# Software-pipelining the graph-convolution block: the first weight product, y0 and the h1 split run one unit ahead, and the adjacency product on u two units ahead

A Trainium2 kernel in raw Bass, reviewed for correctness before it was run.

## The reference

~~~python
import numpy as np
import jax
import jax.numpy as jnp
def _softmax(x, axis=-1):
    return jax.nn.softmax(x, axis=axis)
def _gelu(x):
    return jax.nn.gelu(x, approximate=True)
def _silu(x):
    return jax.nn.silu(x)
def _sigmoid(x):
    return jax.nn.sigmoid(x)
def _layernorm(x, axis=-1, eps=1e-05):
    m = jnp.mean(x, axis=axis, keepdims=True)
    v = jnp.var(x, axis=axis, keepdims=True)
    return (x - m) / jnp.sqrt(v + eps)
def _scatter_add(tgt, idx, src, axis=0):
    return tgt.at[idx].add(src)
def _segment_sum(src, seg, n):
    return jax.ops.segment_sum(src, seg, n)
kernel_name = 'mk_adj_preln_d2_adj_r2_2acc98'
def setup_inputs(seed: int=0):
    np.random.seed(seed)
    _w = jnp.asarray
    def _rec_inputs():
        import jax
        import jax.numpy as jnp
        _gk = jax.random.key(seed)
        x = -0.000125 + 0.9999 * jax.random.normal(jax.random.fold_in(_gk, 1), (32, 256, 128), jnp.float32)
        _a = jax.random.bernoulli(jax.random.fold_in(_gk, 2), 0.015625, (256, 256))
        _a = jnp.logical_or(_a, jnp.swapaxes(_a, -1, -2))
        _a = jnp.logical_or(_a, jnp.eye(256, dtype=bool))
        _af = _a.astype(jnp.float32)
        _af = _af * jax.random.uniform(jax.random.fold_in(_gk, 3), (256, 256), jnp.float32, 0.05, 0.000488281)
        adj = _af
        return (x, adj)
    x, adj = _rec_inputs()
    def _L0_gnn_setup():
        import jax, jax.numpy as jnp
        import numpy as np
        B, T, D, H = (64, 1024, 128, 128)
        MAX_SKIP = 4
        def _lstm_last(Wih, Whh, bih, bhh, xs):
            N, _, Hd = xs.shape
            bias = bih + bhh
            def step(carry, x_t):
                h, c = carry
                g = x_t @ Wih.T + h @ Whh.T + bias
                i, f, gg, o = jnp.split(g, 4, axis=-1)
                c = jax.nn.sigmoid(f) * c + jax.nn.sigmoid(i) * jnp.tanh(gg)
                h = jax.nn.sigmoid(o) * jnp.tanh(c)
                return ((h, c), None)
            init = (jnp.zeros((N, Hd), xs.dtype), jnp.zeros((N, Hd), xs.dtype))
            (h_last, _), _ = jax.lax.scan(step, init, jnp.swapaxes(xs, 0, 1))
            return h_last
        key = jax.random.key(seed)
        ks = jax.random.split(key, 8)
        s = 0.05
        x = jax.random.normal(ks[0], (B, T, D), jnp.float32)
        adj = jax.random.uniform(ks[1], (T, T), jnp.float32) / T
        Wg0 = jax.random.normal(ks[2], (D, H), jnp.float32) * s
        bg0 = jnp.zeros((H,), jnp.float32)
        Wg1 = jax.random.normal(ks[3], (H, H), jnp.float32) * s
        bg1 = jnp.zeros((H,), jnp.float32)
        Wih = jax.random.normal(ks[4], (MAX_SKIP, 4 * H, H), jnp.float32) * s
        Whh = jax.random.normal(ks[5], (MAX_SKIP, 4 * H, H), jnp.float32) * s
        bih = jax.random.normal(ks[6], (MAX_SKIP, 4 * H), jnp.float32) * s
        bhh = jax.random.normal(ks[7], (MAX_SKIP, 4 * H), jnp.float32) * s
        return dict(x=x, adj=adj, Wg0=Wg0, bg0=bg0, Wg1=Wg1, bg1=bg1, Wih=Wih, Whh=Whh, bih=bih, bhh=bhh)
    _L0_gnn_all = _L0_gnn_setup()
    _L0_gnn_in = {k: v for k, v in _L0_gnn_all.items() if k in ('Wg0', 'bg0', 'Wg1', 'bg1', 'Wih', 'Whh', 'bih', 'bhh')}
    del _L0_gnn_all
    def _L1_gnn_setup():
        import jax, jax.numpy as jnp
        import numpy as np
        EPS_LN = 1e-05
        def _layernorm(x, g, b):
            mu = x.mean(-1, keepdims=True)
            var = ((x - mu) ** 2).mean(-1, keepdims=True)
            return (x - mu) / jnp.sqrt(var + EPS_LN) * g + b
        key = jax.random.key(seed)
        B, N, D, H = (4, 1024, 128, 4)
        hid = int(D * 2.0)
        ks = jax.random.split(key, 12)
        x = jax.random.normal(ks[0], (B, N, D), jnp.float32)
        Au = jax.random.uniform(ks[1], (N, N)) < 0.004
        A = jnp.logical_or(Au, Au.T)
        A = A.at[jnp.arange(N), jnp.arange(N)].set(False)
        Af = A.astype(jnp.float32)
        deg = Af.sum(axis=1)
        L = jnp.diag(deg) - Af
        adjacency = Af + jnp.eye(N, dtype=jnp.float32)
        s = lambda k, sh, f: jax.random.normal(k, sh, jnp.float32) * f
        sc = 1.0 / np.sqrt(D)
        Wc = s(ks[2], (D, D), sc)
        bc = jnp.zeros((D,), jnp.float32)
        Wq = s(ks[3], (D, D), sc)
        Wk = s(ks[4], (D, D), sc)
        Wv = s(ks[5], (D, D), sc)
        Wo = s(ks[6], (D, D), sc)
        bo = jnp.zeros((D,), jnp.float32)
        W1 = s(ks[7], (D, hid), sc)
        b1 = jnp.zeros((hid,), jnp.float32)
        W2 = s(ks[8], (hid, D), 1.0 / np.sqrt(hid))
        b2 = jnp.zeros((D,), jnp.float32)
        g1 = jnp.ones((D,), jnp.float32)
        be1 = jnp.zeros((D,), jnp.float32)
        g2 = jnp.ones((D,), jnp.float32)
        be2 = jnp.zeros((D,), jnp.float32)
        g3 = jnp.ones((D,), jnp.float32)
        be3 = jnp.zeros((D,), jnp.float32)
        return dict(x=x, L=L, adjacency=adjacency, Wc=Wc, bc=bc, g1=g1, be1=be1, Wq=Wq, Wk=Wk, Wv=Wv, Wo=Wo, bo=bo, g2=g2, be2=be2, W1=W1, b1=b1, W2=W2, b2=b2, g3=g3, be3=be3)
    _L1_gnn_all = _L1_gnn_setup()
    _L1_gnn_in = {k: v for k, v in _L1_gnn_all.items() if k in ('Wc', 'bc', 'g1', 'be1', 'Wq', 'Wk', 'Wv', 'Wo', 'bo', 'g2', 'be2', 'W1', 'b1', 'W2', 'b2', 'g3', 'be3')}
    del _L1_gnn_all
    return {'x': x, 'adj': adj, 'L0_gnn_Wg0': _L0_gnn_in['Wg0'], 'L0_gnn_bg0': _L0_gnn_in['bg0'], 'L0_gnn_Wg1': _L0_gnn_in['Wg1'], 'L0_gnn_bg1': _L0_gnn_in['bg1'], 'L0_gnn_Wih': _L0_gnn_in['Wih'], 'L0_gnn_Whh': _L0_gnn_in['Whh'], 'L0_gnn_bih': _L0_gnn_in['bih'], 'L0_gnn_bhh': _L0_gnn_in['bhh'], 'L1_gnn_Wc': _L1_gnn_in['Wc'], 'L1_gnn_bc': _L1_gnn_in['bc'], 'L1_gnn_g1': _L1_gnn_in['g1'], 'L1_gnn_be1': _L1_gnn_in['be1'], 'L1_gnn_Wq': _L1_gnn_in['Wq'], 'L1_gnn_Wk': _L1_gnn_in['Wk'], 'L1_gnn_Wv': _L1_gnn_in['Wv'], 'L1_gnn_Wo': _L1_gnn_in['Wo'], 'L1_gnn_bo': _L1_gnn_in['bo'], 'L1_gnn_g2': _L1_gnn_in['g2'], 'L1_gnn_be2': _L1_gnn_in['be2'], 'L1_gnn_W1': _L1_gnn_in['W1'], 'L1_gnn_b1': _L1_gnn_in['b1'], 'L1_gnn_W2': _L1_gnn_in['W2'], 'L1_gnn_b2': _L1_gnn_in['b2'], 'L1_gnn_g3': _L1_gnn_in['g3'], 'L1_gnn_be3': _L1_gnn_in['be3']}
def reference(x, adj, L0_gnn_Wg0, L0_gnn_bg0, L0_gnn_Wg1, L0_gnn_bg1, L0_gnn_Wih, L0_gnn_Whh, L0_gnn_bih, L0_gnn_bhh, L1_gnn_Wc, L1_gnn_bc, L1_gnn_g1, L1_gnn_be1, L1_gnn_Wq, L1_gnn_Wk, L1_gnn_Wv, L1_gnn_Wo, L1_gnn_bo, L1_gnn_g2, L1_gnn_be2, L1_gnn_W1, L1_gnn_b1, L1_gnn_W2, L1_gnn_b2, L1_gnn_g3, L1_gnn_be3):
    import jax
    import jax.numpy as jnp
    def _L0_gnn_ref(x, adj, Wg0, bg0, Wg1, bg1, Wih, Whh, bih, bhh):
        import jax, jax.numpy as jnp
        import numpy as np
        B, T, D, H = (64, 1024, 128, 128)
        MAX_SKIP = 4
        def _lstm_last(Wih, Whh, bih, bhh, xs):
            N, _, Hd = xs.shape
            bias = bih + bhh
            def step(carry, x_t):
                h, c = carry
                g = x_t @ Wih.T + h @ Whh.T + bias
                i, f, gg, o = jnp.split(g, 4, axis=-1)
                c = jax.nn.sigmoid(f) * c + jax.nn.sigmoid(i) * jnp.tanh(gg)
                h = jax.nn.sigmoid(o) * jnp.tanh(c)
                return ((h, c), None)
            init = (jnp.zeros((N, Hd), xs.dtype), jnp.zeros((N, Hd), xs.dtype))
            (h_last, _), _ = jax.lax.scan(step, init, jnp.swapaxes(xs, 0, 1))
            return h_last
        h = jax.nn.relu(jnp.einsum('ts,bsh->bth', adj, x @ Wg0 + bg0))
        h = jax.nn.relu(jnp.einsum('ts,bsh->bth', adj, h @ Wg1 + bg1))
        Bv, Tv, Hd = h.shape
        for p in range(1, MAX_SKIP + 1):
            nw = Tv // p
            wins = h[:, :nw * p, :].reshape(Bv * nw, p, Hd)
            last = _lstm_last(Wih[p - 1], Whh[p - 1], bih[p - 1], bhh[p - 1], wins)
            idx = jnp.arange(nw) * p + (p - 1)
            h = h.at[:, idx, :].set(last.reshape(Bv, nw, Hd))
        return h
    def _L1_gnn_ref(x, L, adjacency, Wc, bc, g1, be1, Wq, Wk, Wv, Wo, bo, g2, be2, W1, b1, W2, b2, g3, be3):
        import jax, jax.numpy as jnp
        import numpy as np
        EPS_LN = 1e-05
        def _layernorm(x, g, b):
            mu = x.mean(-1, keepdims=True)
            var = ((x - mu) ** 2).mean(-1, keepdims=True)
            return (x - mu) / jnp.sqrt(var + EPS_LN) * g + b
        B, N, D = x.shape
        H = 4
        hd = D // H
        eig = jnp.linalg.eigvalsh(L)
        lam_max = eig[-1] + 1e-08
        L_norm = 2.0 * L / lam_max - jnp.eye(N, dtype=L.dtype)
        xp = jnp.einsum('mn,bnf->bmf', L_norm, x)
        h = xp @ Wc + bc
        h = _layernorm(h, g1, be1)
        h = jax.nn.relu(h)
        x1 = h + x
        q = (x1 @ Wq).reshape(B, N, H, hd).transpose(0, 2, 1, 3)
        k = (x1 @ Wk).reshape(B, N, H, hd).transpose(0, 2, 1, 3)
        v = (x1 @ Wv).reshape(B, N, H, hd).transpose(0, 2, 1, 3)
        scores = jnp.einsum('bhnd,bhmd->bhnm', q, k) / np.sqrt(hd).astype(np.float32)
        scores = jnp.where(adjacency[None, None] > 0, scores, jnp.float32(-1000000000.0))
        attn = jax.nn.softmax(scores, axis=-1)
        o = jnp.einsum('bhnm,bhmd->bhnd', attn, v)
        o = o.transpose(0, 2, 1, 3).reshape(B, N, D)
        o = o @ Wo + bo
        x2 = _layernorm(x1 + o, g2, be2)
        m = jax.nn.gelu(x2 @ W1 + b1, approximate=False) @ W2 + b2
        return _layernorm(x2 + m, g3, be3)
    h = jnp.maximum(_layernorm(x, axis=-1), 0.0)
    x = x + _L0_gnn_ref(h, adj, L0_gnn_Wg0, L0_gnn_bg0, L0_gnn_Wg1, L0_gnn_bg1, L0_gnn_Wih, L0_gnn_Whh, L0_gnn_bih, L0_gnn_bhh)
    h = jnp.maximum(_layernorm(x, axis=-1), 0.0)
    x = x + _L1_gnn_ref(h, adj, adj, L1_gnn_Wc, L1_gnn_bc, L1_gnn_g1, L1_gnn_be1, L1_gnn_Wq, L1_gnn_Wk, L1_gnn_Wv, L1_gnn_Wo, L1_gnn_bo, L1_gnn_g2, L1_gnn_be2, L1_gnn_W1, L1_gnn_b1, L1_gnn_W2, L1_gnn_b2, L1_gnn_g3, L1_gnn_be3)
    return x
_drawn_inputs = setup_inputs
def setup_inputs(seed=0):
    import zlib
    import numpy as np
    out = dict(_drawn_inputs(seed))
    spreads = {'L0_gnn_bg0': (0.0, 0.8),
     'L0_gnn_bg1': (0.0, 0.8),
     'L1_gnn_bc': (0.0, 0.1),
     'L1_gnn_g1': (1.0, 0.2),
     'L1_gnn_be1': (0.0, 0.1),
     'L1_gnn_bo': (0.0, 0.1),
     'L1_gnn_g2': (1.0, 0.2),
     'L1_gnn_be2': (0.0, 0.1),
     'L1_gnn_b1': (0.0, 0.1),
     'L1_gnn_b2': (0.0, 0.1),
     'L1_gnn_g3': (1.0, 0.2),
     'L1_gnn_be3': (0.0, 0.1)}
    factors = {'L0_gnn_Wg0': 8.0,
     'L0_gnn_Wg1': 8.0,
     'L0_gnn_Wih': 8.0,
     'L0_gnn_Whh': 8.0,
     'L0_gnn_bih': 2.825,
     'L0_gnn_bhh': 2.929}
    for name, (base, spread) in spreads.items():
        noise = np.random.default_rng([zlib.crc32(name.encode()), seed]).standard_normal(out[name].shape)
        drawn = base * np.exp(spread * noise) if base else spread * noise
        out[name] = jnp.asarray(drawn.astype(out[name].dtype))
    for name, factor in factors.items():
        out[name] = (out[name] * factor).astype(out[name].dtype)
    return out
~~~

## The kernel before

This version passed the check below.

Parts that the change does not touch are left out, as marked.

~~~python
from contextlib import ExitStack
import concourse.bass as bass
from concourse import mybir
F32 = mybir.dt.float32
F32R = mybir.dt.float32r
BF16 = mybir.dt.bfloat16
F16 = mybir.dt.float16
ALU = mybir.AluOpType
ACT = mybir.ActivationFunctionType
AX = mybir.AxisListType
RMAX = bass.bass_isa.ReduceOp.max
P = 128
NB, T, D = 32, 256, 128
TILES = NB * T // P
UB = 2
UT = UB * T // P
UW = UB * T
UNITS = NB // UB
CHUNK = 8
EPS = 1e-5
SQUARINGS = 16
MAX_SKIP = 4
HS = T + 2
HEADS, HD = 4, 32
HID = 256
SCALE = HD ** -0.5
MASKED = -(2.0 ** 100)
I, F, G, O = range(4)
LANE_B = 8
LANES = 2
LSTM_TURNS = NB // (LANE_B * LANES)
# ... lines 32 to 38 left out
STEPS = lane_steps()
# ... lines 40 to 56 left out
def build(nc, d, out):
    with ExitStack() as top:
        def sem(name):
            return top.enter_context(nc.semaphore(name))
        def count(name, per=1):
            return Count(sem(name), per)
        def sb(name, shape, dt=F32, ctx=top):
            return ctx.enter_context(nc.sbuf_tensor(name, shape, dt))
        ps = top.enter_context(nc.psum_tensor("ps", [P, 8, 512], F32))
        X = sb("X", [P, TILES, D])
        adj_sb = sb("adj_sb", [P, 2, T])
        adjT = sb("adjT", [P, 2, T])
        LT = sb("LT", [P, 2, T])
# ... lines 70 to 142 left out
        WX = sb("WX", [P, 2, MAX_SKIP, 4 * D], F32R, lstm_ctx)
        WH = sb("WH", [P, 2, MAX_SKIP, 4 * D], F32R, lstm_ctx)
        bias = sb("bias", [P, MAX_SKIP * 4], F32, lstm_ctx)
        S = sb("S", [P, 2, T], F32, lstm_ctx)
        M = sb("M", [P, 2, T], F32, lstm_ctx)
# ... lines 148 to 155 left out
        PS_TR, PS_SQ = 6, 7
        EARLY = TILES // CHUNK + 1
        LATE = SQUARINGS - EARLY
# ... lines 159 to 186 left out
        with ExitStack() as ctx:
# ... lines 188 to 216 left out
            h1_lo = count("h1_lo")
            a1_mm = count("a1_mm")
            a1_hi = count("a1_hi")
            a1_lo = count("a1_lo")
            g_split = sem("g_split")
            w1_mm = count("w1_mm")
            y1_out = count("y1_out")
            hi_made = count("hi_made")
            lo_made = count("lo_made")
            split = sem("split")
            w_hi = sem("w_hi")
            W_PARTS = 4
            part = MAX_SKIP * 4 * D * 2 // W_PARTS
            def w_part(k, n):
                W = (WX, WH)[n // 2]
                return W[:, k, :, :].rearrange("p a b -> p (a b)")[:, n % 2 * part:(n % 2 + 1) * part]
            def w_raw_part(n):
                return W_raw[:, n // 2, n % 2 * part:(n % 2 + 1) * part]
            PS_A0, PS_W0, PS_A1, PS_W1 = 1, 2, 3, 4
            with nc.Block() as block:
                @block.sync
                def _(sp):
                    sp.dma_start(adj_sb[:], d["adj"]).then_inc(consts_loaded, 16)
                    sp.dma_start(adjT[:], d["adjT"]).then_inc(consts_loaded, 16)
                    for c in range(TILES // CHUNK):
                        tiles = slice(c * CHUNK, (c + 1) * CHUNK)
                        sp.dma_start(X[:, tiles, :], d["x"][:, tiles, :]).then_inc(x_loaded[c], 16)
                        if c == 0:
                            sp.dma_start(Wg[:], d["Wg"]).then_inc(consts_loaded, 16)
                            sp.dma_start(bg0[:], d["bg0"].to_broadcast([P, D])).then_inc(consts_loaded, 16)
                            sp.dma_start(cols[:], d["cols"]).then_inc(consts_loaded, 16)
                    sp.dma_start(W_raw[:, 0, :], d["Wih"]).then_inc(weights_loaded, 16)
                    sp.dma_start(W_raw[:, 1, :], d["Whh"]).then_inc(weights_loaded, 16)
                    sp.dma_start(bias_raw[:], d["lstm_b"]).then_inc(weights_loaded, 16)
                    sp.dma_start(rows[:], d["rows"].unsqueeze(0).broadcast_to([P, 9, D])).then_inc(weights_loaded, 16)
                    for W, n in ((Wc, "Wc"), (Wq, "Wq"), (Wk, "Wk"), (Wv, "Wv"), (Wo, "Wo"), (W1, "W1"), (W2, "W2")):
                        sp.dma_start(W[:], d[n]).then_inc(l1_loaded, 16)
                @block.gpsimd
                def _(pool):
                    nc.gpsimd.memset(ident2[:], 0.0).then_inc(const_made, 1)
                    nc.gpsimd.memset(ones[:], 1.0).then_inc(const_made, 1)
                    nc.gpsimd.memset(minus_half[:], -0.5).then_inc(const_made, 1)
                    nc.gpsimd.memset(eps[:], EPS).then_inc(const_made, 1)
                    pool.wait_ge(const_made, 4)
                    nc.gpsimd.affine_select(out=ident2[:], in_=ident2[:], compare_op=ALU.not_equal, fill=1.0, base=0,
                                            pattern=[[P, 2], [-1, T]], channel_multiplier=1).then_inc(const_made, 1)
                    pool.wait_ge(eig, 3)
                    nc.gpsimd.partition_all_reduce(norm_all[:], norms[:], P, RMAX).then_inc(eig, 1)
                    for H in (Hhi, Hlo):
                        nc.gpsimd.memset(H[:, :, T:HS].bitcast(F32), 0.0).then_inc(const_made, 1)
                    u_lo.start(pool)
                    for n in range(W_PARTS):
                        pool.wait_ge(w_hi, n + 1)
                        hi, lo = (w_part(k, n) for k in range(2))
                        nc.gpsimd.tensor_tensor(lo, w_raw_part(n), hi.bitcast(F32), ALU.subtract).then_inc(split, 1)
                    nc.gpsimd.tensor_tensor(bias[:], bias_raw[:, 0, :], bias_raw[:, 1, :], ALU.add).then_inc(split, 1)
                    pool.wait_ge(split, W_PARTS + 1)
                    def body(unit, par):
                        pool.wait_ge(u_hi.sem, u_hi.done(unit))
                        nc.gpsimd.tensor_tensor(u[1][:, par, :, :], u32[:], u[0][:, par, :, :].bitcast(F32),
                                                ALU.subtract).then_inc(u_lo.sem, 1)
                    with pool.Fori(0, UNITS // 2) as g:
                        for par in range(2):
                            body(g * 2 + par, par)
                @block.vector
                def _(dve):
                    for c in (a0_out, y0_out, h1_lo, a1_lo, y1_out, lo_made, tr_used):
                        c.start(dve)
                    dve.wait_ge(consts_loaded, 80)
                    nc.vector.tensor_tensor(S[:], adj_sb[:], adjT[:], ALU.add).then_inc(eig, 1)
                    nc.vector.tensor_scalar(maskb[:], adj_sb[:], 0.0, MASKED, ALU.is_le, ALU.mult)
                    nc.vector.tensor_reduce(rowsum[:], adj_sb[:], AX.X, ALU.add).then_inc(stats, 1)
                    dve.wait_ge(eig, 1)
                    nc.vector.tensor_scalar(S[:], S[:], 0.5, None, ALU.mult).then_inc(eig, 1)
                    dve.wait_ge(eig, 2)
                    nc.vector.tensor_reduce(norms[:], S[:], AX.X, ALU.add, apply_absolute_value=True).then_inc(eig, 1)
                    dve.wait_ge(stats, 1)
                    for k in range(UT):
                        nc.vector.tensor_scalar(bias0[:, k, :], bg0[:], rowsum[:, k % 2:k % 2 + 1], None, ALU.mult)
                    dve.wait_ge(const_made, 5)
                    nc.vector.tensor_copy(identb[:], ident)
                    dve.wait_ge(eig, 4)
                    nc.vector.tensor_reduce(shift[:], norm_all[:], AX.X, ALU.max).then_inc(eig, 1)
                    dve.wait_ge(eig, 5)
                    nc.vector.tensor_scalar(shift[:], shift[:], 1e-12, None, ALU.add).then_inc(eig, 1)
                    dve.wait_ge(eig, 6)
                    nc.vector.scalar_tensor_tensor(M[:], ident2[:], shift[:], S[:], ALU.mult, ALU.add).then_inc(eig, 1)
                    dve.wait_ge(eig, 8)
                    for k in range(2):
                        last = nc.vector.tensor_copy(rowsum_b[:, k, :], ps[:, 0, 0:T])
                    last.then_inc(eig, 1)
                    for k, (hi, lo, src) in enumerate(((adj_hi[:], adj_lo[:], adjT[:]),
                                                       (Wg1[0][:], Wg1[1][:], Wg[:, 1, :]))):
                        nc.vector.tensor_copy(hi, src).then_inc(g_split, 1)
                        dve.wait_ge(g_split, 2 * k + 1)
                        nc.vector.tensor_tensor(lo, src, hi.bitcast(F32), ALU.subtract).then_inc(g_split, 1)
                    for c in range(TILES // CHUNK):
                        dve.wait_ge(x_loaded[c], 16)
                        for k in range(c * CHUNK, (c + 1) * CHUNK):
                            last = nc.vector.bn_stats(bn[:, k, :], X[:, k, :])
                        last.then_inc(bn_made, 1)
                        dve_squaring(dve, c)
                    dve.wait_ge(bn_made, TILES // CHUNK)
                    layernorm_stats(dve, None, 1)
                    dve_squaring(dve, EARLY - 1)
                    def take_a0(unit):
                        dve.wait_ge(a0_mm.sem, a0_mm.done(unit))
                        dve.wait_ge(w0_mm.sem, w0_mm.done(unit - 1))
                        nc.vector.tensor_copy(A0[:], ps[:, PS_A0, :]).then_inc(a0_out.sem, 1)
                    def take_y1(unit, par):
                        dve.wait_ge(w1_mm.sem, w1_mm.done(unit))
                        nc.vector.scalar_tensor_tensor(y1[:, par, :, :].rearrange("p a b -> p (a b)"),
                                                       rowsum_b[:].rearrange("p a b -> p (a b)"), cols[:, 0:1],
                                                       ps[:, PS_W1, :], ALU.mult, ALU.add).then_inc(y1_out.sem, 1)
                    def make_lo(unit, par):
                        dve.wait_ge(hi_made.sem, hi_made.done(unit))
                        b = bass.ds(unit * UB, UB)
                        nc.vector.scalar_tensor_tensor(Hlo[:, b, 0:T], y1[:, par, :, :], 0.0,
                                                       Hhi[:, b, 0:T].bitcast(F32), ALU.max,
                                                       ALU.subtract).then_inc(lo_made.sem, 1)
                    def body(unit, par, back, more):
                        dve.wait_ge(w0_mm.sem, w0_mm.done(unit))
                        nc.vector.tensor_tensor(y0[:].rearrange("p a b -> p (a b)"), ps[:, PS_W0, :],
                                                bias0[:].rearrange("p a b -> p (a b)"), ALU.add).then_inc(y0_out.sem, 1)
                        if more:
                            take_a0(unit + 1)
                        dve.wait_ge(h1_hi.sem, h1_hi.done(unit))
                        dve.wait_ge(a1_mm.sem, a1_mm.done(unit - 1))
                        nc.vector.scalar_tensor_tensor(h1[1][:], y0[:], 0.0, h1[0][:].bitcast(F32), ALU.max,
                                                       ALU.subtract).then_inc(h1_lo.sem, 1)
                        if back > 1:
                            make_lo(unit - 2, par)
                        if back:
                            take_y1(unit - 1, 1 - par)
                        dve.wait_ge(a1_hi.sem, a1_hi.done(unit))
                        nc.vector.tensor_tensor(A1[1][:], ps[:, PS_A1, :], A1[0][:].bitcast(F32),
                                                ALU.subtract).then_inc(a1_lo.sem, 1)
                    take_a0(0)
                    dve.wait_ge(sum_sq.sem, sum_sq.done(EARLY))
                    walk(dve, body)
                    make_lo(UNITS - 2, 0)
                    take_y1(UNITS - 1, 1)
                    make_lo(UNITS - 1, 1)
                @block.scalar
                def _(act):
                    for c in (u_made, u_hi, h1_hi, a1_hi, hi_made, m_made, sum_sq):
                        c.start(act)
                    act.wait_ge(eig, 7)
                    act_sum_squares(act, 0, eig_junk)
                    for n in range(EARLY - 1):
                        act_squaring(act, n, eig_junk)
                        k = n - (EARLY - 1 - W_PARTS)
                        if k == 0:
                            act.wait_ge(weights_loaded, 64)
                        if k >= 0:
                            nc.scalar.activation(w_part(0, k), w_raw_part(k), ACT.Copy).then_inc(w_hi, 1)
                    for c in range(TILES // CHUNK):
                        act.wait_ge(x_loaded[c], 16)
                    layernorm_stats(None, act, 1)
                    def make_u(unit, par):
                        act.wait_ge(u_lo.sem, u_lo.done(unit - 1))
                        for k in range(UT):
                            tile = bass.ds(unit * UT + k, 1)
                            last = nc.scalar.activation(u32[:, k, :], X[:, tile, :].rearrange("p a b -> p (a b)"),
                                                        ACT.Relu, bias=nmr[:, tile], scale=rstd[:, tile])
                        last.then_inc(u_made.sem, 1)
                        act.wait_ge(u_made.sem, u_made.done(unit))
                        act.wait_ge(a0_mm.sem, a0_mm.done(unit - 2))
                        nc.scalar.activation(u[0][:, par, :, :], u32[:], ACT.Copy).then_inc(u_hi.sem, 1)
                    def make_hi(unit, par):
                        act.wait_ge(y1_out.sem, y1_out.done(unit))
                        nc.scalar.activation(Hhi[:, bass.ds(unit * UB, UB), 0:T], y1[:, par, :, :],
                                             ACT.Relu).then_inc(hi_made.sem, 1)
                    def body(unit, par, back, more):
                        act.wait_ge(y0_out.sem, y0_out.done(unit))
                        act.wait_ge(a1_mm.sem, a1_mm.done(unit - 1))
                        nc.scalar.activation(h1[0][:], y0[:], ACT.Relu).then_inc(h1_hi.sem, 1)
                        if more > 1:
                            make_u(unit + 2, par)
                        if back:
                            make_hi(unit - 1, 1 - par)
                        act.wait_ge(a1_mm.sem, a1_mm.done(unit))
                        act.wait_ge(w1_mm.sem, w1_mm.done(unit - 1))
                        nc.scalar.activation(A1[0][:], ps[:, PS_A1, :], ACT.Copy).then_inc(a1_hi.sem, 1)
                    make_u(0, 0)
                    act_squaring(act, EARLY - 1, eig_junk)
                    make_u(1, 1)
                    walk(act, body)
                    make_hi(UNITS - 1, 1)
                @block.tensor
                def _(pe):
                    for c in (a0_mm, w0_mm, a1_mm, w1_mm, sq_mm, tr_mm):
                        c.start(pe)
                    pe.wait_ge(const_made, 5)
                    pe.wait_ge(consts_loaded, 80)
                    pe.wait_ge(eig, 7)
                    for k in range(2):
                        last = nc.tensor.matmul(ps[:, 0, 0:T], ones[:], adjT[:, k, :], start=k == 0, stop=k == 1)
                    last.then_inc(eig, 1)
                    pe.wait_ge(eig, 9)
                    def graph(hi, lo, bank):
                        for b in range(UB):
                            for k in range(2):
                                for n, (a, c) in enumerate(((hi, adj_hi), (hi, adj_lo), (lo, adj_hi))):
                                    last = nc.tensor.matmul(ps[:, bank, b * T:(b + 1) * T], a[:, 2 * b + k, :],
                                                            c[:, k, :], start=k + n == 0, stop=(k, n) == (1, 2))
                        return last
                    def graph_u(unit, par):
                        pe.wait_ge(u_lo.sem, u_lo.done(unit))
                        pe.wait_ge(a0_out.sem, a0_out.done(unit - 1))
                        graph(u[0][:, par, :, :], u[1][:, par, :, :], PS_A0).then_inc(a0_mm.sem, 1)
                    def weights1(unit):
                        pe.wait_ge(a1_lo.sem, a1_lo.done(unit))
                        pe.wait_ge(y1_out.sem, y1_out.done(unit - 1))
                        for n, (a, c) in enumerate(((0, 0), (0, 1), (1, 0))):
                            last = nc.tensor.matmul(ps[:, PS_W1, :], Wg1[a][:], A1[c][:], start=n == 0, stop=n == 2)
                        last.then_inc(w1_mm.sem, 1)
                    def body(unit, par, back, more):
                        pe.wait_ge(a0_out.sem, a0_out.done(unit))
                        pe.wait_ge(y0_out.sem, y0_out.done(unit - 1))
                        for k in range(UT):
                            last = nc.tensor.matmul(ps[:, PS_W0, k * P:(k + 1) * P], A0[:, k * P:(k + 1) * P],
                                                    Wg[:, 0, :], start=True, stop=True)
                        last.then_inc(w0_mm.sem, 1)
                        if more:
                            graph_u(unit + 1, 1 - par)
                        if back:
                            weights1(unit - 1)
                        pe.wait_ge(h1_lo.sem, h1_lo.done(unit))
                        graph(h1[0], h1[1], PS_A1).then_inc(a1_mm.sem, 1)
                    for n in range(EARLY):
                        pe_square(pe, n)
                        pe_trace(pe, n)
                    pe.wait_ge(g_split, 4)
                    graph_u(0, 0)
                    walk(pe, body)
                    weights1(UNITS - 1)
        with ExitStack() as ctx:
            names = ("gi", "gf", "gg", "go", "cell", "tc", "h32")
            buf = {n: sb(f"{n}_l", [P, LANES, 512], F32, ctx) for n in names}
            hhi = sb("hhi_l", [P, LANES, 512], F32R, ctx)
            hlo = sb("hlo_l", [P, LANES, 512], F32R, ctx)
            NSTEP = len(STEPS)
            RSTEP = recurrent(NSTEP)
            gate_mm = [[count(f"gate_mm{L}_{g}", RSTEP if g == F else NSTEP) for g in range(4)] for L in range(LANES)]
            gate_act = [[count(f"gate_act{L}_{g}", RSTEP if g == F else NSTEP) for g in range(4)] for L in range(LANES)]
            terms = [count(f"terms{L}", 2 * RSTEP) for L in range(LANES)]
            cell_made = [count(f"cell_made{L}", NSTEP) for L in range(LANES)]
            tanh_made = [count(f"tanh_made{L}", NSTEP) for L in range(LANES)]
            h_made = [count(f"h_made{L}", NSTEP) for L in range(LANES)]
            h_hi = [count(f"h_hi{L}", NSTEP) for L in range(LANES)]
            h_lo = [count(f"h_lo{L}", NSTEP) for L in range(LANES)]
            def walk_steps(first, second, turn):
                for n in range(NSTEP):
                    starts = STEPS[n][4] == 0
                    for L in range(LANES):
                        first(turn, L, n)
                        if not starts:
                            second(turn, L, n)
                    if starts:
                        for L in range(LANES):
                            second(turn, L, n)
            def width(n):
                return STEPS[n][2] * STEPS[n][3]
            def state(H, turn, L, n, t, windows):
                p, b0, nb, _, _ = STEPS[n]
                return H[:, bass.ds(turn * (LANES * LANE_B) + (L * LANE_B + b0), nb), t:t + (windows - 1) * p + 1:p]
            with nc.Block() as block:
                @block.tensor
                def _(pe):
                    for L in range(LANES):
                        for g in range(4):
                            gate_mm[L][g].start(pe)
                    def step(turn, L, n):
                        p, b0, nb, windows, t = STEPS[n]
                        N = width(n)
                        pe.wait_ge(gate_act[L][O].sem, gate_act[L][O].done(turn, n))
                        if t == 0 and last_writer(n):
                            pe.wait_ge(h_lo[L].sem, h_lo[L].done(turn, last_writer(n)))
                        xs = [state(H, turn, L, n, t, windows) for H in (Hhi, Hlo)]
                        hs = [H[:, L, 0:N] for H in (hhi, hlo)]
                        order = (I, G, F, O) if t else (I, G, O)
                        def mm(W, g, w, v, start=False, stop=False):
                            return nc.tensor.matmul(ps[:, 4 * L + g, 0:N], W[:, w, p - 1, g * P:(g + 1) * P], v,
                                                    start=start, stop=stop)
                        for g in order:
                            mm(WX, g, 0, xs[0], start=True)
                            mm(WX, g, 0, xs[1])
                            last = mm(WX, g, 1, xs[0], stop=t == 0)
                            if t == 0:
                                last.then_inc(gate_mm[L][g].sem, 1)
                        if t == 0:
                            return
                        pe.wait_ge(h_hi[L].sem, h_hi[L].done(turn, n))
                        for g in (I, G):
                            mm(WH, g, 0, hs[0])
                            mm(WH, g, 1, hs[0])
                        pe.wait_ge(h_lo[L].sem, h_lo[L].done(turn, n))
                        for g in (I, G):
                            mm(WH, g, 0, hs[1], stop=True).then_inc(gate_mm[L][g].sem, 1)
                        for g in (F, O):
                            mm(WH, g, 0, hs[0])
                            mm(WH, g, 1, hs[0])
                            mm(WH, g, 0, hs[1], stop=True).then_inc(gate_mm[L][g].sem, 1)
                    with pe.Fori(0, LSTM_TURNS) as turn:
                        for n in range(NSTEP):
                            for L in range(LANES):
                                step(turn, L, n)
                @block.scalar
                def _(act):
                    for L in range(LANES):
                        tanh_made[L].start(act)
                        for g in range(4):
                            gate_act[L][g].start(act)
                    dst = {I: "gi", F: "gf", G: "gg", O: "go"}
                    def gates(turn, L, n):
                        p, b0, nb, windows, t = STEPS[n]
                        N = width(n)
                        act.wait_ge(cell_made[L].sem, cell_made[L].done(turn, n))
                        act.wait_ge(h_made[L].sem, h_made[L].done(turn, n))
                        for g in ((I, G, F, O) if t else (I, G, O)):
                            seen = recurrent(n + 1) if g == F else n + 1
                            act.wait_ge(gate_mm[L][g].sem, gate_mm[L][g].done(turn, seen))
                            a = nc.scalar.activation(buf[dst[g]][:, L, 0:N], ps[:, 4 * L + g, 0:N],
                                                     ACT.Tanh if g == G else ACT.Sigmoid,
                                                     bias=bias[:, 4 * (p - 1) + g:4 * (p - 1) + g + 1])
                            a.then_inc(gate_act[L][g].sem, 1)
                    def tanh_cell(turn, L, n):
                        N = width(n)
                        act.wait_ge(cell_made[L].sem, cell_made[L].done(turn, n + 1))
                        nc.scalar.activation(buf["tc"][:, L, 0:N], buf["cell"][:, L, 0:N],
                                             ACT.Tanh).then_inc(tanh_made[L].sem, 1)
                    with act.Fori(0, LSTM_TURNS) as turn:
                        walk_steps(gates, tanh_cell, turn)
                @block.vector
                def _(dve):
                    for L in range(LANES):
                        for c in (terms, cell_made, h_made, h_hi, h_lo):
                            c[L].start(dve)
                    def cell(turn, L, n):
                        p, b0, nb, windows, t = STEPS[n]
                        N = width(n)
                        v = {k: b[:, L, 0:N] for k, b in buf.items()}
                        dve.wait_ge(gate_act[L][G].sem, gate_act[L][G].done(turn, n + 1))
                        if t == 0:
                            dve.wait_ge(tanh_made[L].sem, tanh_made[L].done(turn, n))
                            nc.vector.tensor_tensor(v["cell"], v["gi"], v["gg"], ALU.mult).then_inc(cell_made[L].sem, 1)
                        else:
                            nc.vector.tensor_tensor(v["gi"], v["gi"], v["gg"], ALU.mult).then_inc(terms[L].sem, 1)
                            dve.wait_ge(gate_act[L][F].sem, gate_act[L][F].done(turn, recurrent(n + 1)))
                            nc.vector.tensor_tensor(v["gf"], v["gf"], v["cell"], ALU.mult).then_inc(terms[L].sem, 1)
                            dve.wait_ge(terms[L].sem, terms[L].done(turn, 2 * recurrent(n + 1)))
                            nc.vector.tensor_tensor(v["cell"], v["gi"], v["gf"], ALU.add).then_inc(cell_made[L].sem, 1)
                    def hidden(turn, L, n):
                        p, b0, nb, windows, t = STEPS[n]
                        N = width(n)
# ... lines 573 to 679 left out
        with ExitStack() as ctx:
# ... lines 681 to 749 left out
            PS_T, PS_O, PS_G = 4, 6, 7
# ... lines 751 to 754 left out
            with nc.Block() as block:
                @block.gpsimd
                def _(pool):
# ... lines 758 to 791 left out
                    def make_x2(unit):
# ... lines 793 to 797 left out
                        nc.gpsimd.tensor_tensor(X[:, tiles, :], X[:, tiles, :], row(BE3),
                                                ALU.add).then_inc(late_sums.sem, 1)
                    def body(unit, par, back, more):
                        if more:
                            rstd_of(0, unit + 1)
                            scale(0, unit + 1, z1, G1, BE1, z1)
                        if back:
                            rstd_of(1, unit - 1)
                        if more:
                            keep_x1(unit + 1, 1 - par)
                            split_v(unit + 1, 1 - par)
                        if back:
                            make_x2(unit - 1)
                    rstd_of(0, 0)
# ... lines 812 to 819 left out
                def _(act):
# ... lines 821 to 868 left out
                    def turn_p(unit, s):
                        act.wait_ge(pT_mm.sem, pT_mm.done(unit, s + 1))
                        act.wait_ge(o_mm.sem, o_mm.done(unit, s - 1))
                        nc.scalar.activation(probT[:, s % 2, 0, :, :].rearrange("p a b -> p (a b)"),
                                             ps[:, PS_T:PS_T + 2, :].rearrange("p a b -> p (a b)"),
                                             ACT.Copy).then_inc(pT_hi.sem, 1)
                    def body(unit, par, back, more):
                        if more > 1:
                            make_u(unit + 2, par)
                        turn_p(unit, 0)
                        exps(unit, 1)
                        if more:
                            normalise(0, unit + 1, t1, z1)
                        if back:
                            turn_o(unit - 1)
                        turn_p(unit, 1)
                        exps(unit, 2)
                        if back > 1:
                            turn_x2(unit - 2)
                        if more:
# ... lines 889 to 891 left out
                        if more:
                            qkv(unit + 1, 1 - par)
                        if back:
                            normalise(1, unit - 1, y2, z2)
                        turn_p(unit, 3)
# ... lines 897 to 914 left out
                def _(dve):
# ... lines 916 to 978 left out
                    def moments_y2(unit):
                        dve.wait_ge(y2_out.sem, y2_out.done(unit))
                        moments(1, unit, y2)
                    def body(unit, par, back, more):
                        if more:
                            conv(unit + 1)
                        row_max(unit, 1)
                        if back:
                            make_o(unit - 1, 3)
                        if more:
# ... lines 989 to 992 left out
                        turn_p(unit, 1)
                        if back:
                            add_o(unit - 1, 1 - par)
                        if more:
                            make_x1(unit + 1, 1 - par)
                        row_max(unit, 3)
                        make_o(unit, 1)
                        if back:
                            moments_y2(unit - 1)
                        turn_p(unit, 2)
# ... lines 1003 to 1019 left out
                def _(pe):
# ... lines 1021 to 1098 left out
                    def weigh_v(unit, par, s):
# ... lines 1100 to 1113 left out
                        last.then_inc(o_mm.sem, 1)
                    def body(unit, par, back, more):
                        if more:
                            conv(unit + 1)
                        score(unit, 1, 1)
                        if back:
                            weigh_v(unit - 1, 1 - par, 3)
                        turn_p(unit, 0)
                        score(unit, 2, 0)
                        if more:
                            pe.wait_ge(t1_out.sem, t1_out.done(unit + 1))
                        if back:
                            turn_o(unit - 1)
                        score(unit, 2, 1)
                        weigh_v(unit, par, 0)
                        turn_p(unit, 1)
                        score(unit, 3, 0)
                        if back:
                            pe.wait_ge(o_out.sem, o_out.done(unit, 1))
                            out_proj(unit - 1)
                        score(unit, 3, 1)
                        if back > 1:
                            turn_x2(unit - 2)
                        weigh_v(unit, par, 1)
# ... lines 1138 to 1167 left out
        with ExitStack() as ctx:
# ... lines 1169 to 1195 left out
            with nc.Block() as block:
# ... lines 1197 to 1208 left out
                def _(pe):
                    hid_mm.start(pe)
                    m_mm.start(pe)
                    def hidden(unit, s):
                        for j in range(2):
                            pe.wait_ge(gelu_made.sem, gelu_made.done(unit - 2, j + 1))
                            nc.tensor.matmul(ps[:, 2 * s + j, :], W1[:, j * P:(j + 1) * P],
                                             X2T[:, bass.ds(unit * UW, UW)], start=True,
                                             stop=True).then_inc(hid_mm.sem, 1)
                    def body(unit, s, turn, back, more):
                        if more:
                            hidden(unit + 1, 1 - s)
# ... lines 1221 to 1231 left out
                def _(act):
# ... lines 1233 to 1240 left out
                    def normalise(unit, s):
# ... lines 1242 to 1246 left out
                        last.then_inc(z3_made.sem, 1)
                    def body(unit, s, turn, back, more):
                        if more:
                            gelu(unit + 1, 1 - s)
                        if back:
                            normalise(unit - 1, 1 - s)
                    gelu(0, 0)
# ... lines 1254 to 1256 left out
                def _(pool):
# ... lines 1258 to 1269 left out
                    def scale(unit, s):
                        pool.wait_ge(z3_made.sem, z3_made.done(unit))
                        nc.gpsimd.tensor_tensor(z3[:, s, :, :], z3[:, s, :, :], row(G3),
                                                ALU.mult).then_inc(zg3_made.sem, 1)
                    def body(unit, s, turn, back, more):
                        rstd_of(unit, s)
                        if back:
                            scale(unit - 1, 1 - s)
                    pairs(pool, body)
                    scale(UNITS - 1, 1)
                @block.vector
                def _(dve):
                    for c in (y3_out, st3, res_made):
                        c.start(dve)
                    def result(unit, s, turn):
                        dve.wait_ge(zg3_made.sem, zg3_made.done(unit))
                        dve.wait_ge(stored[s].sem, stored[s].done(turn - 1))
                        nc.vector.tensor_tensor(res[:, s, :, :], z3[:, s, :, :], X[:, bass.ds(unit * UT, UT), :],
                                                ALU.add).then_inc(res_made.sem, 1)
                    def body(unit, s, turn, back, more):
                        dve.wait_ge(m_mm.sem, m_mm.done(unit))
                        dve.wait_ge(z3_made.sem, z3_made.done(unit - 2))
# ... lines 1292 to 1298 left out
                        moments_of(dve, bn3[:, s, :, :], mo3[:, s, :, :], st3, unit, 1)
                        if back > 1:
                            result(unit - 2, s, turn - 1)
                    pairs(dve, body)
                    result(UNITS - 2, 0, UNITS // 2 - 1)
                    result(UNITS - 1, 1, UNITS // 2 - 1)
def kernel(**inputs):
# ... lines 1306 to 1332 left out
    d = {k: nc.dram_tensor(f"in_{k}", v.shape, F32, kind="ExternalInput").ap() for k, v in arrays.items()}
    out = nc.dram_tensor("out", (P, TILES, D), F32, kind="ExternalOutput").ap()
# ... lines 1335 to 1338 left out
~~~

## The change

The change shortens the dependent chain inside each unit of the two-layer graph convolution. The first layer's weight product, its bias add and the high/low split of h1 move one unit ahead of the second layer. The adjacency product on u and the copy of A0 move two units ahead. Each engine gets a short prologue for units 0 and 1, so that TensorE always has independent matmuls while VectorE and ScalarE evacuate PSUM. The arithmetic and the buffers stay the same.

~~~diff
--- before.py
+++ after.py
@@ -333,27 +333,35 @@
                         b = bass.ds(unit * UB, UB)
                         nc.vector.scalar_tensor_tensor(Hlo[:, b, 0:T], y1[:, par, :, :], 0.0,
                                                        Hhi[:, b, 0:T].bitcast(F32), ALU.max,
                                                        ALU.subtract).then_inc(lo_made.sem, 1)
-                    def body(unit, par, back, more):
+                    def make_y0(unit):
                         dve.wait_ge(w0_mm.sem, w0_mm.done(unit))
                         nc.vector.tensor_tensor(y0[:].rearrange("p a b -> p (a b)"), ps[:, PS_W0, :],
                                                 bias0[:].rearrange("p a b -> p (a b)"), ALU.add).then_inc(y0_out.sem, 1)
-                        if more:
-                            take_a0(unit + 1)
+                    def make_h1(unit):
                         dve.wait_ge(h1_hi.sem, h1_hi.done(unit))
-                        dve.wait_ge(a1_mm.sem, a1_mm.done(unit - 1))
                         nc.vector.scalar_tensor_tensor(h1[1][:], y0[:], 0.0, h1[0][:].bitcast(F32), ALU.max,
                                                        ALU.subtract).then_inc(h1_lo.sem, 1)
+                    def body(unit, par, back, more):
+                        if back:
+                            take_y1(unit - 1, 1 - par)
+                        if more:
+                            make_y0(unit + 1)
                         if back > 1:
                             make_lo(unit - 2, par)
-                        if back:
-                            take_y1(unit - 1, 1 - par)
                         dve.wait_ge(a1_hi.sem, a1_hi.done(unit))
                         nc.vector.tensor_tensor(A1[1][:], ps[:, PS_A1, :], A1[0][:].bitcast(F32),
                                                 ALU.subtract).then_inc(a1_lo.sem, 1)
+                        if more > 1:
+                            take_a0(unit + 2)
+                        if more:
+                            make_h1(unit + 1)
                     take_a0(0)
                     dve.wait_ge(sum_sq.sem, sum_sq.done(EARLY))
+                    make_y0(0)
+                    take_a0(1)
+                    make_h1(0)
                     walk(dve, body)
                     make_lo(UNITS - 2, 0)
                     take_y1(UNITS - 1, 1)
                     make_lo(UNITS - 1, 1)
@@ -386,22 +394,26 @@
                     def make_hi(unit, par):
                         act.wait_ge(y1_out.sem, y1_out.done(unit))
                         nc.scalar.activation(Hhi[:, bass.ds(unit * UB, UB), 0:T], y1[:, par, :, :],
                                              ACT.Relu).then_inc(hi_made.sem, 1)
-                    def body(unit, par, back, more):
+                    def make_h1(unit):
                         act.wait_ge(y0_out.sem, y0_out.done(unit))
                         act.wait_ge(a1_mm.sem, a1_mm.done(unit - 1))
                         nc.scalar.activation(h1[0][:], y0[:], ACT.Relu).then_inc(h1_hi.sem, 1)
+                    def body(unit, par, back, more):
                         if more > 1:
                             make_u(unit + 2, par)
                         if back:
                             make_hi(unit - 1, 1 - par)
                         act.wait_ge(a1_mm.sem, a1_mm.done(unit))
                         act.wait_ge(w1_mm.sem, w1_mm.done(unit - 1))
                         nc.scalar.activation(A1[0][:], ps[:, PS_A1, :], ACT.Copy).then_inc(a1_hi.sem, 1)
+                        if more:
+                            make_h1(unit + 1)
                     make_u(0, 0)
                     act_squaring(act, EARLY - 1, eig_junk)
                     make_u(1, 1)
+                    make_h1(0)
                     walk(act, body)
                     make_hi(UNITS - 1, 1)
                 @block.tensor
                 def _(pe):
@@ -430,26 +442,32 @@
                         pe.wait_ge(y1_out.sem, y1_out.done(unit - 1))
                         for n, (a, c) in enumerate(((0, 0), (0, 1), (1, 0))):
                             last = nc.tensor.matmul(ps[:, PS_W1, :], Wg1[a][:], A1[c][:], start=n == 0, stop=n == 2)
                         last.then_inc(w1_mm.sem, 1)
-                    def body(unit, par, back, more):
+                    def weights0(unit):
                         pe.wait_ge(a0_out.sem, a0_out.done(unit))
                         pe.wait_ge(y0_out.sem, y0_out.done(unit - 1))
                         for k in range(UT):
                             last = nc.tensor.matmul(ps[:, PS_W0, k * P:(k + 1) * P], A0[:, k * P:(k + 1) * P],
                                                     Wg[:, 0, :], start=True, stop=True)
                         last.then_inc(w0_mm.sem, 1)
-                        if more:
-                            graph_u(unit + 1, 1 - par)
+                    def body(unit, par, back, more):
                         if back:
                             weights1(unit - 1)
+                        if more:
+                            weights0(unit + 1)
                         pe.wait_ge(h1_lo.sem, h1_lo.done(unit))
+                        pe.wait_ge(a1_lo.sem, a1_lo.done(unit - 1))
                         graph(h1[0], h1[1], PS_A1).then_inc(a1_mm.sem, 1)
+                        if more > 1:
+                            graph_u(unit + 2, par)
                     for n in range(EARLY):
                         pe_square(pe, n)
                         pe_trace(pe, n)
                     pe.wait_ge(g_split, 4)
                     graph_u(0, 0)
+                    weights0(0)
+                    graph_u(1, 1)
                     walk(pe, body)
                     weights1(UNITS - 1)
         with ExitStack() as ctx:
             names = ("gi", "gf", "gg", "go", "cell", "tc", "h32")
~~~

## The check

The check is the build for the chip, then a run in the instruction-level simulator with its race detector on. The run must end, and the outputs must be finite and agree with the reference within bounds. The ways it can end:

A. it passes
B. a data race: two accesses to the same memory (SBUF, PSUM or DRAM) that nothing orders, a PSUM bank conflict among them
C. a semaphore race: a wait that different increments can meet, or an increment or clear that is not ordered with a wait and can change what the wait sees
D. deadlock or hang: instructions wait on each other for ever, whether the build finds the cycle, the simulator stops, or the run times out
E. NaN or inf turns up in an output or on the way
F. wrong values: finite, but they differ from the reference by more than the check allows
G. a read of memory that was never written or still holds another tile's data, or an access out of bounds
H. the build refuses the kernel: no space, an operand or instruction that the hardware rules do not allow, or a check of the builder such as low-precision accumulation
I. the chip stops the program with an error

## The review, before the run

Notation: u is the unit. `walk` is taken to run units 0..15 with `back` and `more` clipped at 2, as the old `more > 1` and `back > 1` imply.

**Flattened order**
- PE prologue: graph_u(0), weights0(0), graph_u(1). Body u: weights1(u-1), weights0(u+1), graph h1(u), graph_u(u+2).
- DVE prologue: take_a0(0), y0(0), take_a0(1), h1_lo(0). Body u: take_y1(u-1), y0(u+1), make_lo(u-2), a1_lo(u), take_a0(u+2), h1_lo(u+1).
- ACT prologue ends with h1_hi(0). Body u: make_u(u+2), make_hi(u-1), a1_hi(u), h1_hi(u+1). This is the old ACT sequence with the loop cut elsewhere.

**Counts.** `more > 1` holds through u=13, so graph_u and take_a0 cover 0, 1 and then 2..15. `more` holds through u=14, so weights0, y0 and both h1 halves cover 0 and then 1..15. Each count still gets one increment per unit from one engine. The new `a1_lo.done(unit - 1)` asks for done(-1) at u=0. `a1_lo` is among the counts DVE starts, and done(-1) and done(-2) were already used on other counts.

**Deadlock.** Entering body u, a0_out(u+1), y0_out(u), h1_lo(u) and a1_lo(u-1) are all earlier in DVE's order.
- PE can therefore run weights1(u-1), weights0(u+1) and graph h1(u).
- DVE then gets w1_mm(u-1) and w0_mm(u+1). hi_made(u-2) comes from ACT's body u-1.
- ACT gets y1_out(u-1), a1_mm(u) and y0_out(u+1).
- graph_u(u+2) needs a0_out(u+1) and u_lo(u+2). make_u(u+2) needs only u_lo(u+1) and a0_mm(u).
- No cycle remains. The prologue chain graph_u(0), take_a0(0), weights0(0), y0(0), h1_hi(0), h1_lo(0) also closes.

**PSUM banks**
- PS_A0: graph_u(u+2) waits a0_out(u+1). Safe.
- PS_W0: weights0(u+1) waits y0_out(u). Safe.
- PS_A1: graph h1(u) waits a1_lo(u-1), and DVE took a1_hi(u-1) before that read. Both readers are finished, and ACT and DVE do not read together.
- PS_W1: weights1(u-1) waits y1_out(u-2). Safe.

**SBUF buffers**
- A0: take_a0(u+2) waits w0_mm(u+1), the last reader.
- h1[0]: ACT waits a1_mm(u). PE had waited h1_lo(u), so DVE's read is covered too.
- h1[1]: the direct a1_mm wait is gone, but h1_hi(u+1) follows ACT's wait on a1_mm(u). a1_hi(u) gives the same order.
- A1: ACT waits w1_mm(u-1). DVE has that from take_y1.
- y1[par]: take_y1(u) waits w1_mm(u), behind a1_lo(u), which DVE issues after make_lo(u-2). make_lo(u-2) itself waited hi_made(u-2). The epilogue keeps this order.
- u: ACT still waits a0_mm(u-2), and GpSimd follows u_hi.
- eig_junk: the sum_sq(EARLY) wait still precedes the first y0 write.

**Least trusted: y0, a single buffer.** ACT's read of y0(u) is closed, because DVE waits h1_hi(u) before its own read.
- DVE's own read in `make_h1(unit)` is now followed by `make_y0(unit + 1)`, which overwrites y0.
- The waits between them are w1_mm(u-1) and w0_mm(u+1). Those rest on a1_lo(u-1), a0_out(u+1) and y0_out(u), all issued before that read.
- No semaphore therefore proves h1_lo(u) complete. The old order had that proof through a1_mm(u) and a1_hi(u).
- What remains is a same-engine write after a read. The Trainium skill's PSUM page gives VectorE a strict FIFO queue, so the earlier read streams first. The measured hazard on its VectorE page is read-after-write, and that case is covered here: y0_out goes to ACT, then h1_hi returns to DVE.
- Only a detector that demands completion for same-engine write-after-read would object.

**Numerics and build.** Operands, dtypes, shapes and start/stop flags are unchanged. Semaphore and buffer counts are unchanged.

Chances: A 0.64, B 0.25, C 0.02, D 0.04, E 0.01, F 0.02, G 0.01, H 0.01, I 0.00.

Forecast: A

## The result

The version failed with a data race.

~~~text
RaceCondition: Single-core race (core 0)
WRITE(y0) without proper synchronization with prior op READ(y0) which is DVE instruction #104, but this WRITE is only synchronized with DVE instructions through #103.
Prior Instruction I-280 : DVE TensorScalarPtr wait:S[h1_hi]>=3 out=[dt.float32r@h1_lo_set:[[512, 128], [1, 512]]] in=[dt.float32@y0_set:[[512, 128], [1, 512]], 0, dt.float32@h1_hi_set:[[512, 128], [1, 512]]] op0=AluOpType.max reverse0=False op1=AluOpType.subtract reverse1=False apply_transpose=False is_tensor_scalar_addr=False is_scalar_tensor_tensor=True is_tensor_tensor_scan=False negate_second_output=False  update:S[h1_lo]++1
Current Instruction I-282 : DVE TensorTensor wait:S[w0_mm]>=4 out=[dt.float32@y0_set:[[512, 128], [1, 512]]] in=[dt.float32@ps_set+1024:[[4096, 128], [1, 512]], dt.float32@bias0_set:[[512, 128], [1, 512]]] op=AluOpType.add  update:S[y0_out]++1
~~~

## The repair

A later version passed the same check. Against the failing version:

~~~diff
--- before.py
+++ after.py
@@ -330,18 +330,19 @@
                                                        ps[:, PS_W1, :], ALU.mult, ALU.add).then_inc(y1_out.sem, 1)
                     def make_lo(unit, par):
                         dve.wait_ge(hi_made.sem, hi_made.done(unit))
                         b = bass.ds(unit * UB, UB)
                         nc.vector.scalar_tensor_tensor(Hlo[:, b, 0:T], y1[:, par, :, :], 0.0,
                                                        Hhi[:, b, 0:T].bitcast(F32), ALU.max,
                                                        ALU.subtract).then_inc(lo_made.sem, 1)
                     def make_y0(unit):
                         dve.wait_ge(w0_mm.sem, w0_mm.done(unit))
+                        dve.wait_ge(h1_lo.sem, h1_lo.done(unit - 1))
                         nc.vector.tensor_tensor(y0[:].rearrange("p a b -> p (a b)"), ps[:, PS_W0, :],
                                                 bias0[:].rearrange("p a b -> p (a b)"), ALU.add).then_inc(y0_out.sem, 1)
                     def make_h1(unit):
                         dve.wait_ge(h1_hi.sem, h1_hi.done(unit))
                         nc.vector.scalar_tensor_tensor(h1[1][:], y0[:], 0.0, h1[0][:].bitcast(F32), ALU.max,
                                                        ALU.subtract).then_inc(h1_lo.sem, 1)
                     def body(unit, par, back, more):
                         if back:
                             take_y1(unit - 1, 1 - par)
~~~

## Why

The fault is in the new DVE order around `y0`, which is a single buffer. `make_h1(unit)` reads it in `nc.vector.scalar_tensor_tensor(h1[1][:], y0[:], 0.0, ...)`. It now closes the prologue and the body. The next body then runs, with at most `take_y1` in between, `make_y0(unit + 1)`, which overwrites `y0`. Write u for the unit whose h1 was made: the read is h1_lo(u) and the write is y0(u+1).

The only waits DVE passes between the two are on w1_mm(u-1), where `back` holds, and on w0_mm(u+1). Neither proves that h1_lo(u) has finished:

- w0_mm(u+1) comes from `weights0(u + 1)` on PE, which waits for a0_out(u+1) and y0_out(u). Both are DVE instructions issued before h1_lo(u).
- In the new PE body `weights0(unit + 1)` stands before `pe.wait_ge(h1_lo.sem, h1_lo.done(unit))`, so PE itself has not yet seen h1_lo(u).
- w1_mm(u-1) rests on a1_lo(u-1), which is earlier still.

The message agrees. The prior instruction is a DVE TensorScalarPtr that reads `y0`, waits on h1_hi and updates h1_lo. The current one is a DVE TensorTensor that writes `y0`, waits on w0_mm and updates y0_out. The thresholds, 3 and 4, differ by one, as they should for u and u+1.

The count fits as well. The latest DVE instruction that w0_mm(u+1) proves is take_a0(u+1). In both prologue and body, take_a0(u+1) stands directly before h1_lo(u). So the write is ordered "through #103" and lacks exactly #104.

The version before the change had two proofs. DVE waited for a1_hi(u) before the next body's y0(u+1), and a1_hi(u) follows a1_mm(u), before which PE had waited for h1_lo(u). Also, PE ran the weight product for u+1 in the next body, after that same wait, so w0_mm(u+1) carried the proof too. The change moved the write ahead of the first and moved `weights0` ahead of the second.

The repair is one line in `make_y0`: `dve.wait_ge(h1_lo.sem, h1_lo.done(unit - 1))`. It names the read directly: y0(unit) may start only when h1_lo(unit-1), the last DVE reader of the old contents, has completed. ACT's read of the same contents was already covered, because h1_lo waits for h1_hi.

The line is a real ordering, not a way around the check. It cannot deadlock by itself, since DVE issued h1_lo(unit-1) earlier in its own stream, and for unit 0 it asks for done(-1), as other waits here do. The rest of the pipelining is unchanged in the version that passed, so the advanced PE, ACT and DVE orders are not at fault under this check.

Three things stay open. The definition of `Count` is left out, so 3 and 4 cannot be turned into unit numbers. The message also does not name I-281, which lies between the two instructions. What the added wait costs in time is not shown.

## On a chip

Nothing shown demonstrates harm on a chip. The Trainium skill's PSUM page gives VectorE a strict FIFO queue, and its VectorE page measures stale data only for a same-engine read after a write, whereas this is a write after a read, so the fault may exist only for the checker. Neither page guarantees that the order is safe.

## The review in hindsight

The review found the exact place: it named `y0` as least trusted, listed the waits between read and overwrite, and concluded "No semaphore therefore proves h1_lo(u) complete." The tool reported just that. The review still forecast A and gave B 0.25.

Its sentence "Only a detector that demands completion for same-engine write-after-read would object." was right. What went wrong was the weight: it took program order on one engine as likely to count as ordering for the check, and did not test this against the code.

The version that passed gave a hint the other way. DVE waits on its own increments, as in `dve.wait_ge(eig, 1)` before the in-place scaling of `S` and `dve.wait_ge(stats, 1)` before `rowsum` is used. Both guard reads after writes, so they do not settle a write after a read. For `y0`, the old order had a semaphore proof that included h1_lo(u). The review said so itself and saw that the change removed it. With no printed precedent for an unproven reuse, B deserved more than 0.25.

## What to carry to other kernels

When work is moved one unit ahead on a single buffer, find the last reader of the old contents on every engine, the writer's own included, and name the semaphore that proves that read complete before the overwrite. This race detector does not accept program order on VectorE for a write after a read. A reorder can remove an ordering that existed only through a chain across other engines, so retrace the chain behind each remaining wait. If it ends before the read, wait on the reader's own semaphore.
